# Path-aligned context fusion, quantised feed-forward, cross-attention and top-two routed experts

A Trainium2 kernel in raw Bass, and a series of changes to it. Each change is traced through the code, then its result is given.

The kernel runs in phases over 2048 rows held as 16 tiles of 128 in `m.x`. `align` finds a minimum-cost path with a 12-row `ring` of scans and walks it back hop by hop. `ffn` and `attention` are software pipelines: each engine's `pipeline` call issues its stages tile by tile with fixed lags, over buffers mostly paired by tile parity. `route` and `experts` sort rows into expert slots, fetch them by indirect DMA and add two weighted results per row. Inside a block, engines are ordered by semaphores, and most stages wait for counts derived from their tile number.

## The inputs

The reference program's inputs, by name, type and shape:

~~~text
x: float32 [8, 256, 256]
ctx_1024: float32 [8, 77, 256]
g_xattn: float32 [2]
g_ffn: float32 [2]
L0_ffn_ln1_g: float32 [256]
L0_ffn_ln1_b: float32 [256]
L0_ffn_w1: float32 [1024, 256]
L0_ffn_b1: float32 [1024]
L0_ffn_ln2_g: float32 [1024]
L0_ffn_ln2_b: float32 [1024]
L0_ffn_w2: float32 [256, 1024]
L0_ffn_b2: float32 [256]
L1_xattn_tab_g: float32 [256]
L1_xattn_tab_b: float32 [256]
L1_xattn_vid_g: float32 [256]
L1_xattn_vid_b: float32 [256]
L1_xattn_Wq: float32 [256, 768]
L1_xattn_Wk: float32 [256, 768]
L1_xattn_Wv: float32 [256, 768]
L1_xattn_q_g: float32 [768]
L1_xattn_q_b: float32 [768]
L1_xattn_k_g: float32 [768]
L1_xattn_k_b: float32 [768]
L1_xattn_Wo: float32 [768, 256]
L1_xattn_bo: float32 [256]
L1_ffn_W1: float32 [8, 256, 1024]
L1_ffn_b1: float32 [8, 1024]
L1_ffn_W2: float32 [8, 1024, 256]
L1_ffn_b2: float32 [8, 256]
L1_ffn_Wg: float32 [256, 8]
L1_ffn_bg: float32 [8]
~~~

## The kernel

This version passes the check below. Parts that the changes do not touch are left out, as marked.

~~~python
from contextlib import ExitStack
import concourse.bass as bass
from concourse import mybir
F32, F16, BF16 = mybir.dt.float32, mybir.dt.float16, mybir.dt.bfloat16
I32, U32 = mybir.dt.int32, mybir.dt.uint32
ALU = mybir.AluOpType
ACT = mybir.ActivationFunctionType
AX = mybir.AxisListType
P = 128
B, TQ, D = 8, 256, 256
S = 77
TILES = B * TQ // P
KD = D // P
HID = 1024
HT = HID // P
HEADS, DH = 12, 64
INNER = HEADS * DH
PAIRS = INNER // P
NE = 8
LN_EPS = 1e-5
BIG = 1e30
MAGIC = 12582912.0
CH, LAG = 4, 2
CW = TQ // CH
PADR = LAG * (CH - 1)
RING = 12
STEPS = -(-(S + PADR) // RING) * RING
DROWS = PADR + STEPS + (STEPS - S) % 2
GROUP = 4
SLOTS = (2 * B * TQ - NE) // P + NE
# ... lines 31 to 35 left out
    def take(self, parts, cols, dtype=F32, at=None):
        if at is not None:
            self.at = at
        words = cols if dtype in (F32, I32, U32) else cols // 2
        view = self.tensor[0:parts, self.at:self.at + words]
        self.at += words
        assert self.at <= self.tensor.shape[1], self.at
        return view if dtype == F32 else view.bitcast(dtype)
def bcast(vector, parts):
    return vector.rearrange("(o n) -> o n", o=1).broadcast_to([parts, vector.shape[0]])
def allocate(nc, ctx, m):
    def region(name, cols):
        return Region(ctx.enter_context(nc.sbuf_tensor(name, [P, cols], F32)))
    psum = ctx.enter_context(nc.psum_tensor("banks", [P, 8, 512], F32))
# ... lines 50 to 77 left out
def align(nc, ctx, m, a):
    def sem(name):
        return nc.alloc_semaphore(name)
    dist_dram = nc.dram_tensor("dist_dram", [B, DROWS, TQ], F32, kind="Internal").ap()
    cost_dram = nc.dram_tensor("cost_dram", [CH * B, STEPS, CW], F32, kind="Internal").ap()
    jump_dram = nc.dram_tensor("jump_dram", [B, S, TQ], F16, kind="Internal").ap()
# ... lines 84 to 129 left out
    NPAD = PADR // 2 + -(-(DROWS - PADR - S) // 2)
# ... lines 131 to 147 left out
    with nc.Block() as block:
# ... lines 149 to 431 left out
        def _(dve):
# ... lines 433 to 438 left out
            for q in range(4):
                dve.wait_ge(s_x[q], 16)
                for t in range(4 * q, 4 * q + 4):
                    dve.bn_stats(stats[:, t, :], m.x[:, t, :]).then_inc(s_st, 1)
                for t in range(4 * q, 4 * q + 4):
                    dve.wait_ge(s_st, t + 1)
                    dve.bn_aggr(mv[:, t, :], stats[:, t, :]).then_inc(s_mv, 1)
            dve.wait_ge(s_const, 4)
            def transposed_context(b):
# ... lines 448 to 450 left out
                dve.tensor_scalar(ctxT[b % 2], m.bank(2 + b % 2)[:, 0, 0:KD * S].rearrange("p (k s) -> p k s", k=KD),
                                  -2.0, None, ALU.mult).then_inc(s_cTc, 1)
            for q in range(4):
                dve.wait_ge(s_r, q + 1)
# ... lines 455 to 472 left out
                dve.reciprocal(sq[:, 2, :], sq[:, 1, :]).then_inc(s_rc, 1)
                dve.wait_ge(s_rc, b + 1)
                dve.wait_ge(s_a, b + 1)
                dve.tensor_tensor(sq[:, 0, :], sq[:, 0, :], sq[:, 2, :], ALU.mult).then_inc(s_ar, 1)
                dve.wait_ge(s_ar, b + 1)
                dve.tensor_tensor(drow[:, b, :], sq[:, 0, :], sq[:, 1, :], ALU.add).then_inc(s_dr, 1)
            dve.wait_ge(s_init, 6)
            dve.wait_ge(s_dist, 16 * CH)
            to_right = [(p - B) % (CH * B) for p in range(CH * B)]
            def step(base, u, turn_no, near):
                t = base + u
                start = isinstance(base, int) and u == 0
                prev, row = ring[:, (u - 1) % RING, :], ring[:, u, :]
                if not start:
                    dve.wait_ge(s_scan, t)
                    if not (isinstance(base, int) and u < 3):
                        dve.wait_ge(s_bnd, t - 2)
                dve.tensor_tensor(diag, prev[:, 1:CW + 1], prev[:, 0:CW], ALU.min).then_inc(s_min, 1)
                if not start:
                    dve.stream_shuffle(shifted[:, u % 2:u % 2 + 1], prev[:, CW:CW + 1], to_right).then_inc(s_shf, 1)
                dve.wait_ge(s_min, t + 1)
                if not (isinstance(base, int) and u < 2):
                    dve.wait_ge(s_bnd, t - 1)
                if u % GROUP == 0 and not isinstance(base, int):
                    dve.wait_ge(s_cost[u // GROUP], 16 * turn_no)
                dve.tensor_tensor_scan(row[:, 1:CW + 1], diag, near[:, u, :],
                                       first if start else row[:, 0:1], ALU.min, ALU.add).then_inc(s_scan, 1)
                if not start:
                    dve.wait_ge(s_shf, t)
                    dve.tensor_tensor(ring[:, (u + 1) % RING, 0:1], shifted[:, u % 2:u % 2 + 1], floor, ALU.max).then_inc(s_bnd, 1)
            for u in range(RING):
                step(0, u, 0, dist)
            with dve.Fori(1, STEPS // RING) as turn_no:
                near = dist[:, bass.ds(turn_no * RING, RING), :]
                for u in range(RING):
                    step(turn_no * RING, u, turn_no, near)
            for g in range(RING // GROUP):
                dve.wait_ge(s_cost[g], 16 * STEPS // RING)
            for buf in (cost, above):
                dve.memset(buf[:, :, 0:1], BIG).then_inc(s_cm, 1)
            dve.memset(above[0:1, :, 1:W1], BIG).then_inc(s_cm, 1)
            dve.wait_ge(s_cm, 3)
            dve.wait_ge(s_cl, 32 * CH)
            up, corner, left = above[:, :, 1:W1], above[:, :, 0:TQ], cost[:, :, 0:TQ]
            iota_b = m.iota[0:S, :].unsqueeze(1).to_broadcast([S, B, TQ])
            dve.tensor_tensor(best, up, corner, ALU.min).then_inc(s_F, 1)
            dve.tensor_tensor(turn, corner, up, ALU.is_le).then_inc(s_F, 1)
            dve.wait_ge(s_F, 1)
            dve.tensor_tensor(stay, left, best, ALU.is_ge).then_inc(s_F, 1)
# ... lines 522 to 525 left out
            dve.wait_ge(s_F, 5)
            for b in range(B):
                scan = dve.tensor_tensor_scan(jump[:, b, :], turn[:, b, :], turn[:, b, :], 0.0, ALU.max, ALU.max)
            scan.then_inc(s_F, 1)
            dve.wait_ge(s_F, 6)
            dve.tensor_copy(djump[:, :, 0:1], jump[:, :, 0:1]).then_inc(s_cm, 1)
            dve.tensor_tensor(djump[:, :, 1:TQ], jump[:, :, 1:TQ], jump[:, :, 0:TQ - 1], ALU.subtract)\
               .then_inc(s_F, 1)
            dve.wait_ge(s_djld, 16)
            HOPS = 19
            with dve.Fori(0, (S - 1) // HOPS) as n:
                low = n * -HOPS + (S - HOPS)
                rows, jumps = path[:, bass.ds(low, HOPS + 1)], djump_b[:, bass.ds(low, HOPS), :]
                for u in reversed(range(HOPS)):
                    dve.wait_ge(s_hop, n * HOPS + (HOPS - u))
                    dve.scalar_tensor_tensor(hopjunk, m.iota[0:B, :], rows[:, u + 1:u + 2], jumps[:, u, :],
                                             ALU.is_le, ALU.mult, accum_out=rows[:, u:u + 1]).then_inc(s_hop, 1)
def pipeline(eng, stages, count, head):
    assert head % 2 == 0
    depth = max(lag for _, lag in stages)
    def turn(k):
        for stage, lag in stages:
            if 0 <= k - lag < count:
                stage(k - lag, (k - lag) % 2)
    for k in range(head):
        turn(k)
    tail = max(head, (count - 2) // 2 * 2)
    if head < tail:
        with eng.Fori(head // 2, tail // 2) as i:
            for u in range(2):
                for stage, lag in stages:
                    stage(i * 2 + (u - lag), (u - lag) % 2)
    for k in range(tail, count + depth):
        turn(k)
# ... lines 560 to 570 left out
def ffn(nc, ctx, m, a):
    def sem(name):
        return nc.alloc_semaphore("f_" + name)
# ... lines 574 to 577 left out
    def pair(cols, dtype=F32, parts=P):
        return [arena.take(parts, cols, dtype) for _ in range(2)]
# ... lines 580 to 588 left out
    HEAD = 8
# ... lines 590 to 592 left out
    def work(t):
        return m.x[:, bass.ds(t, 1), :].rearrange("p t d -> p (t d)")
    with nc.Block() as block:
        @block.sync
        def _(sp):
            for dst, src in ((b1, a["L0_ffn_b1"]), (g2, a["L0_ffn_ln2_g"]), (c2, a["L0_ffn_ln2_b"]), (g1, a["L0_ffn_ln1_g"]),
                             (c1, a["L0_ffn_ln1_b"]), (b2, a["L0_ffn_b2"])):
                sp.dma_start(dst, bcast(src, P)).then_inc(q["ld"], 16)
            sp.dma_start(m.wa.rearrange("p (k n) -> p k n", k=KD),
                         a["L1_xattn_Wq"].rearrange("(k p) n -> p k n", p=P)).then_inc(m.ld_attn, 16)
            sp.dma_start(m.wb.rearrange("p (k n) -> p k n", k=PAIRS),
                         a["L1_xattn_Wo"].rearrange("(k p) n -> p k n", p=P)).then_inc(m.ld_attn, 16)
            for dst, src in ((m.qg, a["L1_xattn_q_g"]), (m.qb, a["L1_xattn_q_b"]), (m.vg, a["L1_xattn_vid_g"]),
                             (m.vb, a["L1_xattn_vid_b"]), (m.bo, a["L1_xattn_bo"])):
                sp.dma_start(dst, bcast(src, P)).then_inc(m.ld_attn, 16)
            sp.dma_start(m.early.tensor[:, :].rearrange("p (e k h) -> p e k h", e=NE, k=KD),
                         a["L1_ffn_W1"].rearrange("e (k p) h -> p e k h", p=P)).then_inc(m.ld_w1, 16)
        @block.gpsimd
        def _(pool):
            wait = Waits(pool, sem("tick_pool"))
            pool.memset(magic, MAGIC).then_inc(q["start"], 1)
            pool.memset(unmagic, -MAGIC).then_inc(q["start"], 1)
            def rstd1(t, p):
                wait(q["mv1"], t + 1, alone=True)
                wait(q["h"], t - 1, alone=True)
                pool.tensor_scalar(r1[p], mv1[p][:, 1:2], 1.0 + LN_EPS, LN_EPS * LN_EPS, ALU.mult,
                                   ALU.add).then_inc(q["v1"], 1)
                wait(q["v1"], t + 1)
                pool.tensor_tensor(r1[p], r1[p], m.power[:, 0:1], ALU.pow).then_inc(q["r1"], 1)
            def mean2(t, p):
                wait(q["g"], t + 1, alone=True)
                wait(q["t2"], t - 1, alone=True)
                pool.tensor_scalar(neg2[p], sum2[p], -1.0 / HID, None, ALU.mult).then_inc(q["neg2"], 1)
            def rstd2(t, p):
                wait(q["sq2"], t + 1, alone=True)
                wait(q["t2"], t - 1, alone=True)
                pool.tensor_scalar(r2[p], sq2[p], 1.0 / HID, LN_EPS, ALU.mult, ALU.add).then_inc(q["v2"], 1)
                wait(q["v2"], t + 1)
                pool.tensor_tensor(r2[p], r2[p], m.power[:, 0:1], ALU.pow).then_inc(q["r2"], 1)
            def affine2(t, p):
                wait(q["t2"], t + 1)
                pool.tensor_tensor(w[p], w[p], g2, ALU.mult).then_inc(q["n2"], 1)
                wait(q["n2"], t + 1)
                pool.tensor_tensor(w[p], w[p], c2, ALU.add).then_inc(q["h2"], 1)
            pipeline(pool, [(mean2, 3), (rstd2, 3), (rstd1, 0), (affine2, 4)], TILES, HEAD)
        @block.scalar
        def _(act):
            wait = Waits(act, sem("tick_act"))
            act.wait_ge(q["start"], 2)
            def scale1(t, p):
                wait(q["sc1"], t + 1)
                act.activation(h[p], h[p], ACT.Identity, bias=magic, scale=sc1[p]).then_inc(q["hr"], 1)
            def round1(t, p):
                wait(q["hr"], t + 1)
# ... lines 647 to 653 left out
            def gelu(t, p):
                wait(q["z"], t + 1)
                wait(q["neg2"], t - 1)
                act.activation(z[p], z[p], ACT.Gelu, accum_out=sum2[p]).then_inc(q["g"], 1)
            def square(t, p):
                wait(q["neg2"], t + 1)
                wait(q["v2"], t - 1)
                wait(q["sq2"], t)
                act.activation(junk, z[p], ACT.Square, bias=neg2[p], accum_out=sq2[p]).then_inc(q["sq2"], 1)
            def scale2(t, p):
                wait(q["sc2"], t + 1)
# ... lines 665 to 716 left out
        def _(dve):
            wait = Waits(dve, sem("tick_dve"))
            dve.wait_ge(q["ld"], 96)
            def path_mask(b):
# ... lines 721 to 724 left out
                dve.scalar_tensor_tensor(mask, m.iota[0:S, :], v1, half_mask, ALU.is_le, ALU.mult)\
                   .then_inc(q["mask"], 1)
            def next_mask(t, p):
                if p and not (isinstance(t, int) and t == TILES - 1):
                    wait(q["E"], t + 1)
                    path_mask((t + 1) // 2)
            def add_aligned(t, p):
                wait(q["E"], t + 1)
                dve.scalar_tensor_tensor(work(t), m.bank(0)[:, 0, 0:D], m.tanh[:, 0:1], work(t),
# ... lines 734 to 739 left out
            def quant(t, p, k, am, inv, sc, f, src, wscale):
# ... lines 741 to 745 left out
                dve.tensor_tensor(f[p], inv[p], wscale, ALU.mult).then_inc(q["f" + k], 1)
            def norm1(t, p):
                wait(q["r1"], t + 1)
                wait(q["hq"], t - 1)
                wait(q["z"], t - 1)
                dve.scalar_tensor_tensor(h[p], work(t), mv1[p][:, 0:1], g1, ALU.subtract, ALU.mult)\
                   .then_inc(q["t1"], 1)
                wait(q["t1"], t + 1)
                dve.scalar_tensor_tensor(h[p], h[p], r1[p], c1, ALU.mult, ALU.add).then_inc(q["h"], 1)
                wait(q["h"], t + 1)
                quant(t, p, "1", am1, inv1, sc1, f1, h[p], m.wscale[:, 0:1])
            def hidden(t, p):
                wait(q["Z"], t + 1)
                wait(q["f1"], t + 1)
                wait(q["t2"], t - 1)
                dve.scalar_tensor_tensor(z[p], m.bank(2 + 2 * p, 2).rearrange("p n j -> p (n j)"), f1[p], b1,
                                         ALU.mult, ALU.add).then_inc(q["z"], 1)
            def center2(t, p):
                wait(q["neg2"], t + 1)
                wait(q["sq2"], t + 1)
                wait(q["zq"], t - 1)
                wait(q["r2"], t + 1)
                dve.tensor_scalar(w[p], z[p], neg2[p], r2[p], ALU.add, ALU.mult).then_inc(q["t2"], 1)
            def range2(t, p):
                wait(q["h2"], t + 1)
                wait(q["f2"], t - 1)
                quant(t, p, "2", am2, inv2, sc2, f2, w[p], m.wscale[:, 1:2])
            def add_out(t, p):
                wait(q["Y"], t + 1)
                wait(q["f2"], t + 1)
                wait(q["x2"], t)
                dve.scalar_tensor_tensor(out1, m.bank(7)[:, 0, 0:D], f2[p], b2,
                                         ALU.mult, ALU.add).then_inc(q["y"], 1)
                wait(q["y"], t + 1)
                dve.scalar_tensor_tensor(work(t), out1, m.tanh[:, 2:3], work(t), ALU.mult, ALU.add)\
                   .then_inc(q["x2"], 1)
            path_mask(0)
            pipeline(dve, [(hidden, 3), (norm1, 1), (center2, 4), (add_aligned, 0), (next_mask, 0), (range2, 5),
                           (add_out, 6)], TILES, HEAD)
def cap(n):
    return min(n, TILES) if isinstance(n, int) else n
def attention(nc, ctx, m, a):
    def sem(name):
        return ctx.enter_context(nc.semaphore("a_" + name))
    arena = m.arena
    arena.at = 0
    def pair(cols):
        return [arena.take(P, cols) for _ in range(2)]
    h, hT = arena.take(P, D), arena.take(P, D)
    qn, qT, prob, o, oT = pair(INNER), pair(INNER), pair(HEADS * S), pair(INNER), pair(INNER)
    pT = arena.take(S, HEADS * P).rearrange("s (h j) -> s h j", h=HEADS)
    kb = arena.take(P, PAIRS * S).rearrange("p (i s) -> p i s", i=PAIRS)
    out1 = arena.take(P, D)
    st, mv, r = pair(6), pair(2), pair(1)
    spare = m.spare
    m.b2 = spare.take(P, NE * D).rearrange("p (e d) -> p e d", e=NE)
    m.logit = spare.take(P, TILES * NE).rearrange("p (t e) -> p t e", t=TILES)
    m.b1 = spare.take(NE * HT, P)
    wg = spare.take(P, KD * NE).rearrange("p (k e) -> p k e", k=KD)
    bg = spare.take(P, NE)
    y, yT = ([spare.take(P, D) for _ in range(2)] for _ in range(2))
    sty, mvy, ry = ([spare.take(P, n) for _ in range(2)] for n in (6, 2, 1))
    m.y_dram = nc.dram_tensor("y_dram", [TILES * P, D], F32, kind="Internal").ap()
    stq, mvq, rq, top, rden = pair(12), pair(2), pair(1), arena.take(P, HEADS), arena.take(P, HEADS)
    wq = m.wa.rearrange("p (k n) -> p k n", k=KD)
    wo = m.wb.rearrange("p (i n) -> p i n", i=PAIRS)
    HALF = INNER // 2
    HEAD = 10
    names = ("st mv v r t1 h xT hT q stq mvq vq rq qg qn qT qTc kb S top sub exp PT PTc PV rden o oT oTc out o1 x3 "
             "qscale ldg sty mvy vy ry y yp yT G lg").split()
    q = {n: sem(n) for n in names}
    st_y = [sem(f"st_y{p}") for p in range(2)]
    s_ps = m.bank(0, 2)[:, :, 0:HEADS // 2 * S]
    q_ps = m.bank(2, 2)[:, :, 0:HALF]
    t_ps = m.bank(4, 2)[:, :, 0:HALF]
    p_ps = m.bank(6, 2)[:, :, 0:HALF]
    PVW = DH + 1
    pv_ps = [m.bank(3)[:, 0, 0:6 * PVW].rearrange("p (h e) -> p h e", h=6),
             m.bank(2)[:, 0, 0:6 * PVW].rearrange("p (h e) -> p h e", h=6)]
    def work(t):
        return m.x[:, bass.ds(t, 1), :].rearrange("p t d -> p (t d)")
# ... lines 827 to 830 left out
    with nc.Block() as block:
        @block.sync
        def _(sp):
            wait = Waits(sp, sem("tick_sp"))
            for dst, src in ((wg, a["L1_ffn_Wg"].rearrange("(k p) e -> p k e", p=P)), (bg, bcast(a["L1_ffn_bg"], P)),
                             (m.b1, a["L1_ffn_b1"].rearrange("e (k p) -> (e k) p", p=P)),
                             (m.b2.rearrange("p e d -> p (e d)"), bcast(a["L1_ffn_b2"].rearrange("e d -> (e d)"), P))):
                sp.dma_start(dst, src).then_inc(q["ldg"], 16)
            def store(t, p):
                wait(q["y"], t + 1)
                sp.dma_start(m.y_dram[bass.ds(t * P, P), :], y[p]).then_inc(st_y[p], 16)
            pipeline(sp, [(store, 0)], TILES, 6)
            for p in range(2):
                sp.wait_ge(st_y[p], 16 * TILES // 2)
        @block.gpsimd
        def _(pool):
            wait = Waits(pool, sem("tick_pool"))
            def keys(b):
                pool.tensor_copy(kb, m.kT[:, :, bass.ds(b, 1), :].rearrange("p i b s -> p i (b s)"))\
                    .then_inc(q["kb"], 1)
            def rstd(t, p):
                wait(q["mv"], t + 1, alone=True)
                wait(q["h"], t - 1, alone=True)
                pool.tensor_scalar(r[p], mv[p][:, 1:2], 1.0 + LN_EPS, LN_EPS * LN_EPS, ALU.mult, ALU.add)\
                    .then_inc(q["v"], 1)
                wait(q["v"], t + 1)
                pool.tensor_tensor(r[p], r[p], m.power[:, 0:1], ALU.pow).then_inc(q["r"], 1)
            def rstd_q(t, p):
                wait(q["mvq"], t + 1, alone=True)
                wait(q["qn"], t - 1, alone=True)
                pool.tensor_scalar(rq[p], mvq[p][:, 1:2], LN_EPS, None, ALU.add).then_inc(q["vq"], 1)
                wait(q["vq"], t + 1)
                pool.tensor_tensor(rq[p], rq[p], m.power[:, 0:1], ALU.pow).then_inc(q["rq"], 1)
            def next_keys(t, p):
                if p and not (isinstance(t, int) and t == TILES - 1):
                    wait(q["S"], t + 1, alone=True)
                    keys((t + 1) // 2)
            def rstd_y(t, p):
                wait(q["mvy"], t + 1, alone=True)
                wait(q["y"], t - 1, alone=True)
                pool.tensor_scalar(ry[p], mvy[p][:, 1:2], LN_EPS, None, ALU.add).then_inc(q["vy"], 1)
                wait(q["vy"], t + 1)
                pool.tensor_tensor(ry[p], ry[p], m.power[:, 0:1], ALU.pow).then_inc(q["ry"], 1)
            keys(0)
            pipeline(pool, [(rstd, 0), (rstd_q, 2), (next_keys, 3), (rstd_y, 5)], TILES, HEAD)
        @block.scalar
        def _(act):
            wait = Waits(act, sem("tick_act"))
            def copy_x(t, p):
                wait(q["xT"], t + 1)
                wait(q["q"], t)
                act.activation(hT, m.bank(6)[:, 0, 0:D], ACT.Copy).then_inc(q["hT"], 1)
            def copy_q(t, p):
                wait(q["qT"], t + 1)
                wait(q["S"], t - 1)
                act.activation(halves(qT[p]), t_ps, ACT.Copy).then_inc(q["qTc"], 1)
            def exponent(t, p):
                wait(q["sub"], t + 1)
                act.activation(prob[p], prob[p], ACT.Exp).then_inc(q["exp"], 1)
            def copy_p(n):
                def stage(t, p):
                    wait(q["PT"], t * 2 + n + 1)
                    wait(q["PV"], t * 2 - 1 + n)
                    act.activation(halves(pT[:, 6 * n:6 * n + 6, :].rearrange("s h j -> s (h j)")), p_ps[0:S],
                                   ACT.Copy).then_inc(q["PTc"], 1)
                return stage
            def copy_o(t, p):
                wait(q["oT"], t + 1)
                wait(q["out"], t - 1)
                act.activation(halves(oT[p]), t_ps, ACT.Copy).then_inc(q["oTc"], 1)
            def copy_y(t, p):
                wait(q["yp"], t + 1)
                wait(q["xT"], cap(t + 6))
                wait(q["G"], t - 1)
                act.activation(yT[p], m.bank(6)[:, 0, D:2 * D], ACT.Copy).then_inc(q["yT"], 1)
# ... lines 906 to 908 left out
        def _(pe):
            wait = Waits(pe, sem("tick_pe"))
            pe.wait_ge(m.ld_attn, 112)
            def turn_x(t, p):
                wait(q["h"], t + 1)
                if isinstance(t, int):
                    wait(q["hT"], t)
                wait(q["PTc"], t * 2 - 4)
                for k in range(KD):
                    mm = pe.transpose(m.bank(6)[:, 0, k * P:(k + 1) * P], h[:, k * P:(k + 1) * P], m.ident)
                mm.then_inc(q["xT"], 1)
            def turn_y(t, p):
                wait(q["y"], t + 1)
                wait(q["yT"], t)
                wait(q["PTc"], cap(t + 3) * 2)
                for k in range(KD):
                    mm = pe.transpose(m.bank(6)[:, 0, D + k * P:D + (k + 1) * P], y[p][:, k * P:(k + 1) * P],
                                      m.ident)
                mm.then_inc(q["yp"], 1)
            def logits(t, p):
                if isinstance(t, int) and t == 0:
                    wait(q["ldg"], 64)
                wait(q["yT"], t + 1)
                wait(q["qg"], cap(t + 6))
                wait(q["o"], cap(t + 3) * 2)
                wait(q["lg"], t)
# ... lines 935 to 938 left out
            def query(t, p):
                wait(q["hT"], t + 1)
                if isinstance(t, int):
                    wait(q["qg"], t)
                wait(q["o"], t * 2 - 4)
                for n in range(2):
# ... lines 945 to 948 left out
            def turn_q(t, p):
                wait(q["qn"], t + 1)
                if isinstance(t, int):
                    wait(q["qTc"], t)
                wait(q["oTc"], t - 2)
                for i in range(PAIRS):
                    mm = pe.transpose(t_ps[:, i // 3, i % 3 * P:(i % 3 + 1) * P], qn[p][:, i * P:(i + 1) * P],
                                      m.ident)
                mm.then_inc(q["qT"], 1)
            def scores(t, p):
                b = (t - p) // 2
                wait(q["qTc"], t + 1)
                wait(q["kb"], b + 1)
                wait(q["sub"], t)
                for i in range(HEADS):
                    rows = slice(i % 2 * DH, (i % 2 + 1) * DH)
                    mm = pe.matmul(s_ps[:, i % 2, i // 2 * S:(i // 2 + 1) * S],
                                   qT[p][rows, i // 2 * P:(i // 2 + 1) * P], kb[rows, i // 2, :],
                                   start=True, stop=True)
                mm.then_inc(q["S"], 1)
            def turn_p(n):
                def stage(t, p):
                    wait(q["exp"], t + 1)
                    if not n:
                        wait(q["hT"], cap(t + 3))
                        wait(q["yT"], t - 2)
                    wait(q["PTc"], t * 2 + n)
                    for i in range(6):
                        j = 6 * n + i
                        mm = pe.transpose(p_ps[0:S, i // 3, i % 3 * P:(i % 3 + 1) * P],
                                          prob[p][:, j * S:(j + 1) * S], m.ident)
                    mm.then_inc(q["PT"], 1)
                return stage
            def turn_o(t, p):
                wait(q["o"], t * 2 + 2)
                wait(q["qTc"], cap(t + 3))
                for i in range(PAIRS):
                    mm = pe.transpose(t_ps[:, i // 3, i % 3 * P:(i % 3 + 1) * P], o[p][:, i * P:(i + 1) * P],
                                      m.ident)
                mm.then_inc(q["oT"], 1)
            def output(t, p):
                wait(q["oTc"], t + 1)
                wait(q["qg"], cap(t + 4))
                for i in range(PAIRS):
                    mm = pe.matmul(m.bank(2)[:, 0, 0:D], oT[p][:, i * P:(i + 1) * P], wo[:, i, :],
                                   start=(i == 0), stop=(i == PAIRS - 1))
                mm.then_inc(q["out"], 1)
            def values(n):
                def stage(t, p):
                    b = (t - p) // 2
                    wait(q["PTc"], t * 2 + n + 1)
                    wait(q["qg"], cap(t + 3))
                    if n:
                        wait(q["o1"], t)
                        wait(q["lg"], t - 2)
                    for i in range(6):
                        mm = pe.matmul(pv_ps[n][:, i, :], pT[:, 6 * n + i, :],
                                       m.v[:, bass.ds(b, 1), 2 * i + n, :].rearrange("s b e -> s (b e)"),
                                       start=True, stop=True)
                    mm.then_inc(q["PV"], 1)
                return stage
            pipeline(pe, [(turn_y, 7), (turn_x, 2), (turn_q, 3), (turn_p(0), 4), (query, 2), (turn_o, 5), (scores, 3),
                          (turn_p(1), 4), (logits, 7), (output, 5), (values(0), 4), (values(1), 4)],
                     TILES, HEAD)
        @block.vector
        def _(dve):
            wait = Waits(dve, sem("tick_dve"))
            dve.wait_ge(m.ld_attn, 112)
            dve.tensor_scalar(m.qg, m.qg, DH ** -0.5, None, ALU.mult).then_inc(q["qscale"], 1)
            dve.tensor_scalar(m.qb, m.qb, DH ** -0.5, None, ALU.mult).then_inc(q["qscale"], 1)
            dve.wait_ge(q["qscale"], 2)
            def stats(t, p):
                wait(q["mv"], t - 1, alone=True)
                dve.bn_stats(st[p], work(t)).then_inc(q["st"], 1)
                wait(q["st"], t + 1, alone=True)
                wait(q["r"], t - 1, alone=True)
                dve.bn_aggr(mv[p], st[p]).then_inc(q["mv"], 1)
            def norm(t, p):
                wait(q["r"], t + 1)
                wait(q["xT"], t)
                dve.scalar_tensor_tensor(h, work(t), mv[p][:, 0:1], m.vg, ALU.subtract, ALU.mult)\
                   .then_inc(q["t1"], 1)
                wait(q["t1"], t + 1)
                dve.scalar_tensor_tensor(h, h, r[p], m.vb, ALU.mult, ALU.add).then_inc(q["h"], 1)
            def query_stats(t, p):
                wait(q["q"], t + 1)
                wait(q["mvq"], t - 1)
                for n in range(2):
                    dve.bn_stats(stq[p][:, 6 * n:6 * n + 6], q_ps[:, n, :]).then_inc(q["stq"], 1)
                wait(q["stq"], t * 2 + 2, alone=True)
                wait(q["rq"], t - 1, alone=True)
                dve.bn_aggr(mvq[p], stq[p]).then_inc(q["mvq"], 1)
                wait(q["mvq"], t + 1)
                wait(q["qT"], t - 1)
                dve.scalar_tensor_tensor(halves(qn[p]), q_ps, mvq[p][:, 0:1], halves(m.qg), ALU.subtract,
                                         ALU.mult).then_inc(q["qg"], 1)
            def query_norm(t, p):
                wait(q["rq"], t + 1)
                wait(q["qg"], t + 1)
                dve.scalar_tensor_tensor(qn[p], qn[p], rq[p], m.qb, ALU.mult, ALU.add).then_inc(q["qn"], 1)
            def shift(t, p):
                s4 = s_ps.rearrange("p n (h s) -> p n h s", s=S)
                wait(q["S"], t + 1)
                wait(q["sub"], t)
                dve.tensor_reduce(top.rearrange("p (n h) -> p n h", n=2), s4, AX.X, ALU.max).then_inc(q["top"], 1)
                wait(q["top"], t + 1)
                wait(q["PT"], t * 2 - 2)
                dve.tensor_tensor(prob[p].rearrange("p (n h s) -> p n h s", n=2, s=S), s4,
                                  top.rearrange("p (n h) -> p n h", n=2).unsqueeze(3)
                                  .to_broadcast([P, 2, 6, S]), ALU.subtract).then_inc(q["sub"], 1)
            def average(t, p):
                for n in range(2):
                    wait(q["PV"], t * 2 + n + 1)
                    wait(q["o"], t * 2 + n - 1)
                    dve.reciprocal(rden[:, 6 * n:6 * n + 6], pv_ps[n][:, :, DH]).then_inc(q["rden"], 1)
                    wait(q["rden"], t * 2 + n + 1)
                    wait(q["oT"], t - 1)
                    dve.tensor_tensor(o[p].rearrange("p (h n e) -> p n h e", n=2, e=DH)[:, n],
                                      pv_ps[n][:, :, 0:DH],
                                      rden[:, 6 * n:6 * n + 6].unsqueeze(2).to_broadcast([P, 6, DH]),
                                      ALU.mult).then_inc(q["o"], 1)
            def add_out(t, p):
                wait(q["out"], t + 1)
                wait(q["x3"], t)
                dve.tensor_tensor(out1, m.bank(2)[:, 0, 0:D], m.bo, ALU.add).then_inc(q["o1"], 1)
                wait(q["o1"], t + 1)
                dve.scalar_tensor_tensor(work(t), out1, m.tanh[:, 1:2], work(t), ALU.mult, ALU.add)\
                   .then_inc(q["x3"], 1)
            def stats_y(t, p):
                wait(q["x3"], t + 1, alone=True)
                wait(q["mvy"], t - 1, alone=True)
                dve.bn_stats(sty[p], work(t)).then_inc(q["sty"], 1)
                wait(q["sty"], t + 1, alone=True)
                wait(q["ry"], t - 1, alone=True)
                dve.bn_aggr(mvy[p], sty[p]).then_inc(q["mvy"], 1)
            def norm_y(t, p):
                wait(q["ry"], t + 1)
                wait(q["yp"], t - 1)
                wait(st_y[p], t * 8 - p * 8)
                dve.tensor_scalar(y[p], work(t), mvy[p][:, 0:1], ry[p], ALU.subtract, ALU.mult)\
                   .then_inc(q["y"], 1)
            def keep_logits(t, p):
                if isinstance(t, int) and t == 0:
                    wait(q["ldg"], 64)
                wait(q["G"], t + 1)
                wait(q["out"], cap(t + 3))
                dve.tensor_tensor(tile(m.logit, t), m.bank(2)[:, 0, D:D + NE], bg, ALU.add).then_inc(q["lg"], 1)
            pipeline(dve, [(stats, 0), (query_stats, 2), (norm, 1), (query_norm, 2), (norm_y, 6), (shift, 3),
                           (add_out, 5), (keep_logits, 7), (average, 4), (stats_y, 5)], TILES, HEAD)
def route(nc, ctx, m, a):
    def sem(name):
        return ctx.enter_context(nc.semaphore("r_" + name))
    TE, COPIES = TILES * NE, 2 * TILES
    arena = m.arena
    m.weight = arena.take(P, COPIES, at=0).rearrange("p (c t) -> p c t", c=2)
    m.place = arena.take(P, COPIES, U32).rearrange("p (t c) -> p t c", c=2)
    m.token = arena.take(P, SLOTS + 1, U32)
    m.expert = arena.take(P, SLOTS + 1, I32)
# ... lines 1107 to 1113 left out
    def per_tile():
        return arena.take(P, TILES)
# ... lines 1116 to 1130 left out
        def _(sp):
            for e in range(NE):
                sp.dma_start(m.late.tensor[:, e * HT * D:(e + 1) * HT * D].rearrange("p (k d) -> p k d", k=HT),
                             a["L1_ffn_W2"][e].rearrange("(k p) d -> p k d", p=P)).then_inc(m.ld_w2[e], 16)
        @block.gpsimd
        def _(pool):
            pool.memset(ones, 1.0).then_inc(q["const"], 1)
            pool.memset(one, 1.0).then_inc(q["const"], 1)
            pool.wait_ge(q["const"], 2)
            pool.affine_select(out=upper, in_=ones, compare_op=ALU.is_ge, fill=0.0, base=-1,
                               pattern=[[1, P]], channel_multiplier=-1).then_inc(q["const"], 1)
            pool.iota(tokens, [[P, TILES]], base=0, channel_multiplier=1,
                      allow_small_or_imprecise_dtypes=True).then_inc(q["const"], 1)
        @block.scalar
        def _(act):
            act.wait_ge(q["b1T"], 1)
            act.activation(m.b1T.rearrange("p e k -> p (e k)"), m.bank(4)[:, 0, 0:NE * HT], ACT.Copy)\
               .then_inc(q["b1T"], 1)
            act.wait_ge(q["soft"], 2)
            act.activation(prob, prob, ACT.Exp).then_inc(q["e"], 1)
            act.wait_ge(q["soft"], 17)
            act.activation(gap, gap, ACT.Exp).then_inc(q["e"], 1)
        @block.tensor
        def _(pe):
            pe.transpose(m.bank(4)[:, 0, 0:NE * HT], m.b1, m.ident[0:NE * HT, 0:NE * HT]).then_inc(q["b1T"], 1)
            pe.wait_ge(q["const"], 4)
            pe.wait_ge(q["route"], 2)
            pe.matmul(m.bank(5)[:, 0, 0:TE], upper, both.rearrange("p t e -> p (t e)"), start=True, stop=False)
            for t in range(TILES - 1):
                n = TILES - 1 - t
                mm = pe.matmul(m.bank(5)[:, 0, (t + 1) * NE:TE].rearrange("p (t e) -> p t e", e=NE), ones,
                               both[:, t:t + 1, :].to_broadcast([P, n, NE]), start=False, stop=(t == TILES - 2))
            mm.then_inc(q["pe"], 1)
            pe.matmul(m.bank(6)[:, 0, 0:NE], one, used, start=True, stop=True).then_inc(q["pe"], 1)
            pe.wait_ge(q["onehot"], 3)
            for n in range(COPIES):
                mm = pe.matmul(m.bank(7)[:, 0, 0:SLOTS], onlane[:, n, :], inslot[:, n, :],
                               start=(n == 0), stop=(n == COPIES - 1))
            mm.then_inc(q["pe"], 1)
# ... lines 1170 to 1268 left out
def experts(nc, ctx, m, a):
    def sem(name):
        return ctx.enter_context(nc.semaphore("e_" + name))
    arena = m.arena
    arena.at = m.routed_end
    def pair(cols, dtype=F32):
        return [arena.take(P, cols, dtype) for _ in range(2)]
# ... lines 1276 to 1280 left out
    out_dram = nc.dram_tensor("results_dram", [SLOTS * P, D], F32, kind="Internal").ap()
# ... lines 1282 to 1292 left out
        def _(sp):
            wait = Waits(sp, sem("tick_sp"))
            def store(s, p):
                wait(q["res"], s + 1)
                sp.dma_start(out_dram[bass.ds(s * P, P), :], result[p]).then_inc(stored[p], 16)
            pipeline(sp, [(store, 0)], SLOTS, 6)
            sp.wait_ge(stored[0], 16 * ((SLOTS + 1) // 2))
            sp.wait_ge(stored[1], 16 * (SLOTS // 2))
        @block.gpsimd
        def _(pool):
            wait = Waits(pool, sem("tick_pool"))
            def fetch(s, p):
                wait(q["xT"], s - 1, alone=True)
                pool.tensor_copy(col[p], m.token[:, bass.ds(s, 1)]).then_inc(q["col"], 1)
                wait(q["col"], s + 1, alone=True)
                pool.indirect_dma_start(xs[p], None, m.y_dram, bass.IndirectOffsetOnAxis(ap=col[p], axis=0))\
                    .then_inc(ld[p], 16)
            pipeline(pool, [(fetch, 0)], SLOTS, 6)
        @block.scalar
        def _(act):
            wait = Waits(act, sem("tick_act"))
            def copy_x(s, p):
                wait(q["xT"], s + 1)
                wait(q["H"], s)
                act.activation(xT, m.bank(0)[:, 0, 0:D], ACT.Copy).then_inc(q["xTc"], 1)
            def copy_h(s, p):
                wait(q["H"], s + 1)
                wait(q["T"], s)
                act.activation(h.rearrange("p (n j) -> p n j", n=2), h_ps, ACT.Copy).then_inc(q["h"], 1)
            pipeline(act, [(copy_h, 3), (copy_x, 2)], SLOTS, 6)
# ... lines 1323 to 1365 left out
        def _(dve):
            wait = Waits(dve, sem("tick_dve"))
            of = {}
            def load(s, p):
                of[0] = expert_of(dve, s)
            def bias(s, p):
                wait(q["T"], s + 1)
                wait(q["Y"], s)
                b1 = m.b1T[:, bass.ds(of[0], 1), :].rearrange("p e k -> p (e k)").unsqueeze(2)
                dve.tensor_tensor(hT.rearrange("p (k j) -> p k j", k=HT), t_ps, b1.to_broadcast([P, HT, P]),
                                  ALU.add).then_inc(q["b"], 1)
                wait(q["b"], s + 1)
                dve.tensor_scalar(hT, hT, 0.0, None, ALU.max).then_inc(q["hT"], 1)
            def keep(s, p):
                wait(q["Y"], s + 1)
                wait(stored[p], s * 8 - p * 8)
                dve.tensor_tensor(result[p], m.bank(5)[:, 0, 0:D],
                                  m.b2[:, bass.ds(of[0], 1), :].rearrange("p e d -> p (e d)"), ALU.add)\
                   .then_inc(q["res"], 1)
            pipeline(dve, [(load, 3), (bias, 3), (keep, 3)], SLOTS, 6)
    out_t = a["out"].rearrange("b (h p) d -> p (b h) d", p=P)
    def work(t):
        return m.x[:, bass.ds(t, 1), :].rearrange("p t d -> p (t d)")
    with nc.Block() as block:
        @block.gpsimd
        def _(pool):
            wait = Waits(pool, sem("tick_pool2"))
            def fetch(t, p):
                wait(q["x2"], t - 1, alone=True)
                pool.tensor_copy(cols[p], m.place[:, bass.ds(t, 1), :].rearrange("p t c -> p (t c)"))\
                    .then_inc(q["cols"], 1)
                wait(q["cols"], t + 1, alone=True)
                for c in range(2):
                    pool.indirect_dma_start(mine[c][p], None, out_dram,
                                            bass.IndirectOffsetOnAxis(ap=cols[p][:, c:c + 1], axis=0))\
                        .then_inc(fetched[c][p], 16)
            pipeline(pool, [(fetch, 0)], TILES, 6)
        @block.vector
        def _(dve):
            wait = Waits(dve, sem("tick_dve2"))
            def add(t, p):
                wait(fetched[0][p], t * 8 - p * 8 + 16)
                dve.scalar_tensor_tensor(work(t), mine[0][p], m.weight[:, 0, bass.ds(t, 1)], work(t), ALU.mult,
                                         ALU.add).then_inc(q["x1"], 1)
                wait(q["x1"], t + 1)
                wait(fetched[1][p], t * 8 - p * 8 + 16)
                dve.scalar_tensor_tensor(work(t), mine[1][p], m.weight[:, 1, bass.ds(t, 1)], work(t), ALU.mult,
                                         ALU.add).then_inc(q["x2"], 1)
            pipeline(dve, [(add, 0)], TILES, 6)
        @block.sync
        def _(sp):
            for n in range(8):
                sp.wait_ge(q["x2"], 2 * n + 2)
                sp.dma_start(out_t[:, 2 * n:2 * n + 2, :], m.x[:, 2 * n:2 * n + 2, :]).then_inc(s_out, 16)
            sp.wait_ge(s_out, 16 * 8)
def build(nc, a):
    with ExitStack() as ctx:
        m = Memory()
        allocate(nc, ctx, m)
        m.ld_attn = ctx.enter_context(nc.semaphore("ld_attn"))
        m.ld_w1 = ctx.enter_context(nc.semaphore("ld_w1"))
        m.ld_w2 = [ctx.enter_context(nc.semaphore(f"ld_w2_{e}")) for e in range(NE)]
# ... lines 1428 to 1435 left out
_INS = ["x", "ctx_1024", "g_xattn", "g_ffn", "L0_ffn_ln1_g", "L0_ffn_ln1_b", "L0_ffn_w1", "L0_ffn_b1",
# ... lines 1437 to 1440 left out
def kernel(**inputs):
# ... lines 1442 to 1446 left out
    for name in _INS:
        array = np.ascontiguousarray(inputs[name])
        arrays[f"in_{name}_dram"] = array
        a[name] = nc.dram_tensor(f"in_{name}_dram", array.shape, mybir.dt.from_np(array.dtype),
                                 kind="ExternalInput").ap()
    a["out"] = nc.dram_tensor("out_dram", [B, TQ, D], F32, kind="ExternalOutput").ap()
# ... lines 1453 to 1456 left out
~~~

## The check

Each version is built for the chip and then run in the instruction-level simulator with its race detector on. The run must end, and the outputs must be finite and agree with the reference within bounds. A version can fail by a data race (a PSUM bank conflict among them), a semaphore race, a deadlock, NaN or inf, wrong values, a read of memory that it has not written, or a refusal by the build. The simulator fills memory that was never written with NaN and refuses most reads of bytes that still belong to an earlier tile.

## Change 1, to the kernel above

~~~diff
--- before.py
+++ after.py
@@ -479,7 +479,7 @@
             dve.wait_ge(s_init, 6)
             dve.wait_ge(s_dist, 16 * CH)
             to_right = [(p - B) % (CH * B) for p in range(CH * B)]
-            def step(base, u, turn_no, near):
+            def step(base, u, turn_no=0):
                 t = base + u
                 start = isinstance(base, int) and u == 0
                 prev, row = ring[:, (u - 1) % RING, :], ring[:, u, :]
@@ -495,17 +495,16 @@
                     dve.wait_ge(s_bnd, t - 1)
                 if u % GROUP == 0 and not isinstance(base, int):
                     dve.wait_ge(s_cost[u // GROUP], 16 * turn_no)
-                dve.tensor_tensor_scan(row[:, 1:CW + 1], diag, near[:, u, :],
+                dve.tensor_tensor_scan(row[:, 1:CW + 1], diag, dist[:, bass.ds(t, 1), :].rearrange("p t w -> p (t w)"),
                                        first if start else row[:, 0:1], ALU.min, ALU.add).then_inc(s_scan, 1)
                 if not start:
                     dve.wait_ge(s_shf, t)
                     dve.tensor_tensor(ring[:, (u + 1) % RING, 0:1], shifted[:, u % 2:u % 2 + 1], floor, ALU.max).then_inc(s_bnd, 1)
             for u in range(RING):
-                step(0, u, 0, dist)
+                step(0, u)
             with dve.Fori(1, STEPS // RING) as turn_no:
-                near = dist[:, bass.ds(turn_no * RING, RING), :]
                 for u in range(RING):
-                    step(turn_no * RING, u, turn_no, near)
+                    step(turn_no * RING, u, turn_no)
             for g in range(RING // GROUP):
                 dve.wait_ge(s_cost[g], 16 * STEPS // RING)
             for buf in (cost, above):
@@ -532,14 +531,15 @@
             dve.tensor_tensor(djump[:, :, 1:TQ], jump[:, :, 1:TQ], jump[:, :, 0:TQ - 1], ALU.subtract)\
                .then_inc(s_F, 1)
             dve.wait_ge(s_djld, 16)
-            HOPS = 19
+            HOPS = 4
             with dve.Fori(0, (S - 1) // HOPS) as n:
-                low = n * -HOPS + (S - HOPS)
-                rows, jumps = path[:, bass.ds(low, HOPS + 1)], djump_b[:, bass.ds(low, HOPS), :]
-                for u in reversed(range(HOPS)):
-                    dve.wait_ge(s_hop, n * HOPS + (HOPS - u))
-                    dve.scalar_tensor_tensor(hopjunk, m.iota[0:B, :], rows[:, u + 1:u + 2], jumps[:, u, :],
-                                             ALU.is_le, ALU.mult, accum_out=rows[:, u:u + 1]).then_inc(s_hop, 1)
+                for u in range(HOPS):
+                    here = n * -HOPS + (S - 1 - u)
+                    dve.wait_ge(s_hop, n * HOPS + (u + 1))
+                    dve.scalar_tensor_tensor(hopjunk, m.iota[0:B, :], path[:, bass.ds(here + 1, 1)],
+                                             djump_b[:, bass.ds(here, 1), :].rearrange("p i j -> p (i j)"),
+                                             ALU.is_le, ALU.mult,
+                                             accum_out=path[:, bass.ds(here, 1)]).then_inc(s_hop, 1)
 def pipeline(eng, stages, count, head):
     assert head % 2 == 0
     depth = max(lag for _, lag in stages)
@@ -630,11 +630,12 @@
                 wait(q["v2"], t + 1)
                 pool.tensor_tensor(r2[p], r2[p], m.power[:, 0:1], ALU.pow).then_inc(q["r2"], 1)
             def affine2(t, p):
-                wait(q["t2"], t + 1)
-                pool.tensor_tensor(w[p], w[p], g2, ALU.mult).then_inc(q["n2"], 1)
+                wait(q["t2"], t + 1, alone=True)
+                wait(q["r2"], t + 1, alone=True)
+                pool.tensor_scalar(w[p], w[p], r2[p], None, ALU.mult).then_inc(q["n2"], 1)
                 wait(q["n2"], t + 1)
                 pool.tensor_tensor(w[p], w[p], c2, ALU.add).then_inc(q["h2"], 1)
-            pipeline(pool, [(mean2, 3), (rstd2, 3), (rstd1, 0), (affine2, 4)], TILES, HEAD)
+            pipeline(pool, [(affine2, 4), (rstd1, 0), (mean2, 3), (rstd2, 3)], TILES, HEAD)
         @block.scalar
         def _(act):
             wait = Waits(act, sem("tick_act"))
~~~

The change indexes `dist` by `t` inside `step`, runs the hop loop four hops per turn with dynamic offsets, makes `affine2` scale `w[p]` by `r2[p]` in place of `g2`, and reorders the pool stages. Two things are to be checked: whether `here` covers the same rows of `path` and `djump_b` in the same order, and whether `w[p]` reaches `range2` scaled exactly once by `r2` and once by `g2`.

`S` is 77, so `dve.Fori(0, (S - 1) // HOPS)` now makes 19 turns of 4 hops, 76 in all. `here = n * -HOPS + (S - 1 - u)` runs 76, 75, 74, 73, then 72, down to 76 - 72 - 3 = 1. The old loop wrote index `low + u`, with `low` 58, 39, 20, 1 and `u` falling from 18 to 0: also 76 to 1. Both read `path` one column above the write and `djump_b` at the written index, and both wait on `s_hop` for 1 to 76. The rows and their order are kept.

`center2` is outside the diff. It still issues `dve.tensor_scalar(w[p], z[p], neg2[p], r2[p], ALU.add, ALU.mult)`, so the pool receives (z + neg2)·r2. The new `affine2` issues `pool.tensor_scalar(w[p], w[p], r2[p], None, ALU.mult)` and then adds `c2`. `range2` therefore gets (z + neg2)·r2·r2 + c2.

The removed line was the one that applied `g2`. The load of `L0_ffn_ln2_g` still fills it, but no printed line reads it. The second norm has one factor too many and one missing, and this goes through `add_out` into `work(t)`.

Verdict: it gives wrong values.

Result: the version gave wrong values.

~~~text
output 0 (8, 256, 256): relative error 4.636e-01 (under 2e-2 is asked for); farthest at (5, 89, 24): 2.5730819702148438 for -1.1515538692474365
~~~

## Change 2, to the kernel above

~~~diff
--- before.py
+++ after.py
@@ -532,14 +532,15 @@
             dve.tensor_tensor(djump[:, :, 1:TQ], jump[:, :, 1:TQ], jump[:, :, 0:TQ - 1], ALU.subtract)\
                .then_inc(s_F, 1)
             dve.wait_ge(s_djld, 16)
-            HOPS = 19
+            HOPS = 4
             with dve.Fori(0, (S - 1) // HOPS) as n:
-                low = n * -HOPS + (S - HOPS)
-                rows, jumps = path[:, bass.ds(low, HOPS + 1)], djump_b[:, bass.ds(low, HOPS), :]
-                for u in reversed(range(HOPS)):
-                    dve.wait_ge(s_hop, n * HOPS + (HOPS - u))
-                    dve.scalar_tensor_tensor(hopjunk, m.iota[0:B, :], rows[:, u + 1:u + 2], jumps[:, u, :],
-                                             ALU.is_le, ALU.mult, accum_out=rows[:, u:u + 1]).then_inc(s_hop, 1)
+                for u in range(HOPS):
+                    here = n * -HOPS + (S - 1 - u)
+                    dve.wait_ge(s_hop, n * HOPS + (u + 1))
+                    dve.scalar_tensor_tensor(hopjunk, m.iota[0:B, :], path[:, bass.ds(here + 1, 1)],
+                                             djump_b[:, bass.ds(here, 1), :].rearrange("p i j -> p (i j)"),
+                                             ALU.is_le, ALU.mult,
+                                             accum_out=path[:, bass.ds(here, 1)]).then_inc(s_hop, 1)
 def pipeline(eng, stages, count, head):
     assert head % 2 == 0
     depth = max(lag for _, lag in stages)
~~~

The change runs the hop loop four hops per turn instead of nineteen and addresses `path` and `djump_b` through a dynamic offset `here` for each hop. Two things are to be checked: whether `here` takes the same row indices in the same descending order, each within the buffers, and whether each wait on `s_hop` covers the write of the `path` element that the hop reads.

`S` is 77 and `HOPS` is 4, so `dve.Fori(0, (S - 1) // HOPS)` makes 19 turns, 76 hops. `here` is 76 - 4n - u: 76 to 73 in the first turn and 4 to 1 in the last. The old slices gave `low + u` with `low` 58, 39, 20, 1 and `u` from 18 down to 0, which is 76 to 1 with no gap. `djump_b` is read at `here`, rows 76 to 1, and `path` at `here + 1`, columns 77 to 2. The old loop touched exactly these extremes, so every access stays inside the buffers.

Hop number k = 4n + u + 1 waits `s_hop` for `n * HOPS + (u + 1)`, which is k. Each hop increments once, so the loop itself has supplied k - 1, and one count is left for the start value in column 77, whose lines are untouched.

After the first hop, the element read is the `accum_out` of hop k - 1 on the same engine. The Trainium skill, on the page "VectorE: DVE Perf Modes", says that the pipeline drain does not make such a read safe and that a semaphore does. The wait for k is that semaphore, and the same chain orders reuse of `hopjunk`.

Verdict: it passes the check.

Result: the version passed the check.

## Change 3, on top of change 2

This one passes the check and is taken as given; a later change starts from it.

~~~diff
--- before.py
+++ after.py
@@ -479,7 +479,7 @@
             dve.wait_ge(s_init, 6)
             dve.wait_ge(s_dist, 16 * CH)
             to_right = [(p - B) % (CH * B) for p in range(CH * B)]
-            def step(base, u, turn_no, near):
+            def step(base, u, turn_no=0):
                 t = base + u
                 start = isinstance(base, int) and u == 0
                 prev, row = ring[:, (u - 1) % RING, :], ring[:, u, :]
@@ -495,17 +495,16 @@
                     dve.wait_ge(s_bnd, t - 1)
                 if u % GROUP == 0 and not isinstance(base, int):
                     dve.wait_ge(s_cost[u // GROUP], 16 * turn_no)
-                dve.tensor_tensor_scan(row[:, 1:CW + 1], diag, near[:, u, :],
+                dve.tensor_tensor_scan(row[:, 1:CW + 1], diag, dist[:, bass.ds(t, 1), :].rearrange("p t w -> p (t w)"),
                                        first if start else row[:, 0:1], ALU.min, ALU.add).then_inc(s_scan, 1)
                 if not start:
                     dve.wait_ge(s_shf, t)
                     dve.tensor_tensor(ring[:, (u + 1) % RING, 0:1], shifted[:, u % 2:u % 2 + 1], floor, ALU.max).then_inc(s_bnd, 1)
             for u in range(RING):
-                step(0, u, 0, dist)
+                step(0, u)
             with dve.Fori(1, STEPS // RING) as turn_no:
-                near = dist[:, bass.ds(turn_no * RING, RING), :]
                 for u in range(RING):
-                    step(turn_no * RING, u, turn_no, near)
+                    step(turn_no * RING, u, turn_no)
             for g in range(RING // GROUP):
                 dve.wait_ge(s_cost[g], 16 * STEPS // RING)
             for buf in (cost, above):
@@ -626,16 +625,17 @@
                 pool.tensor_scalar(neg2[p], sum2[p], -1.0 / HID, None, ALU.mult).then_inc(q["neg2"], 1)
             def rstd2(t, p):
                 wait(q["sq2"], t + 1, alone=True)
-                wait(q["t2"], t - 1, alone=True)
+                wait(q["h2"], t - 1, alone=True)
                 pool.tensor_scalar(r2[p], sq2[p], 1.0 / HID, LN_EPS, ALU.mult, ALU.add).then_inc(q["v2"], 1)
                 wait(q["v2"], t + 1)
                 pool.tensor_tensor(r2[p], r2[p], m.power[:, 0:1], ALU.pow).then_inc(q["r2"], 1)
             def affine2(t, p):
-                wait(q["t2"], t + 1)
-                pool.tensor_tensor(w[p], w[p], g2, ALU.mult).then_inc(q["n2"], 1)
+                wait(q["t2"], t + 1, alone=True)
+                wait(q["r2"], t + 1, alone=True)
+                pool.tensor_scalar(w[p], w[p], r2[p], None, ALU.mult).then_inc(q["n2"], 1)
                 wait(q["n2"], t + 1)
                 pool.tensor_tensor(w[p], w[p], c2, ALU.add).then_inc(q["h2"], 1)
-            pipeline(pool, [(mean2, 3), (rstd2, 3), (rstd1, 0), (affine2, 4)], TILES, HEAD)
+            pipeline(pool, [(affine2, 4), (rstd1, 0), (mean2, 3), (rstd2, 3)], TILES, HEAD)
         @block.scalar
         def _(act):
             wait = Waits(act, sem("tick_act"))
@@ -765,8 +765,7 @@
                 wait(q["neg2"], t + 1)
                 wait(q["sq2"], t + 1)
                 wait(q["zq"], t - 1)
-                wait(q["r2"], t + 1)
-                dve.tensor_scalar(w[p], z[p], neg2[p], r2[p], ALU.add, ALU.mult).then_inc(q["t2"], 1)
+                dve.scalar_tensor_tensor(w[p], z[p], neg2[p], g2, ALU.add, ALU.mult).then_inc(q["t2"], 1)
             def range2(t, p):
                 wait(q["h2"], t + 1)
                 wait(q["f2"], t - 1)
@@ -781,7 +780,7 @@
                 dve.scalar_tensor_tensor(work(t), out1, m.tanh[:, 2:3], work(t), ALU.mult, ALU.add)\
                    .then_inc(q["x2"], 1)
             path_mask(0)
-            pipeline(dve, [(hidden, 3), (norm1, 1), (center2, 4), (add_aligned, 0), (next_mask, 0), (range2, 5),
+            pipeline(dve, [(hidden, 3), (norm1, 1), (range2, 5), (center2, 4), (add_aligned, 0), (next_mask, 0),
                            (add_out, 6)], TILES, HEAD)
 def cap(n):
     return min(n, TILES) if isinstance(n, int) else n
~~~

## Change 4, on top of change 3

~~~diff
--- before.py
+++ after.py
@@ -765,7 +765,8 @@
                 wait(q["neg2"], t + 1)
                 wait(q["sq2"], t + 1)
                 wait(q["zq"], t - 1)
-                dve.scalar_tensor_tensor(w[p], z[p], neg2[p], g2, ALU.add, ALU.mult).then_inc(q["t2"], 1)
+                wait(q["r2"], t + 1)
+                dve.tensor_scalar(w[p], z[p], neg2[p], r2[p], ALU.add, ALU.mult).then_inc(q["t2"], 1)
             def range2(t, p):
                 wait(q["h2"], t + 1)
                 wait(q["f2"], t - 1)
~~~

The change makes `center2` wait on `r2` and write `w[p]` as `z[p]` plus `neg2[p]`, multiplied by `r2[p]` in place of `g2`. Two things are to be checked: whether the added wait on `r2` is always met by an `rstd2` that does not itself depend on this `center2`, and whether `w[p]` after `affine2` carries one factor of `r2` and one of `g2`.

`center2` of tile t sits in vector turn t + 4 and now waits `wait(q["r2"], t + 1)`. The pool issues `rstd2` of tile t in its turn t + 3, after `sq2` reaches t + 1 and `h2` reaches t - 1. That `h2` count comes from `affine2` of tile t - 2, which waited for `center2` of tile t - 2. `affine2` of tile t - 1, ahead of it in pool turn t + 3, needs `center2` of tile t - 1, from vector turn t + 3. None of these needs `center2` of tile t, so the wait is met. The `h2` wait also keeps `r2[p]` intact for both readers.

`center2` now stores (z + neg2)·r2 in `w[p]`. `affine2`, unchanged from the version it starts from, issues `pool.tensor_scalar(w[p], w[p], r2[p], None, ALU.mult)` and adds `c2`. The result is (z + neg2)·r2·r2 + c2.

The replaced line held the only printed read of `g2`. The gain loaded from `L0_ffn_ln2_g` is never applied, and the row scale is applied twice. `range2` quantises that `w[p]`, and `add_out` adds what follows from it to `work(t)`.

Verdict: it gives wrong values.

Result: the version gave wrong values.

~~~text
output 0 (8, 256, 256): relative error 4.636e-01 (under 2e-2 is asked for); farthest at (5, 89, 24): 2.5730834007263184 for -1.1515542268753052
~~~

## Change 5, to the kernel above

~~~diff
--- before.py
+++ after.py
@@ -794,8 +794,8 @@
     h, hT = arena.take(P, D), arena.take(P, D)
     qn, qT, prob, o, oT = pair(INNER), pair(INNER), pair(HEADS * S), pair(INNER), pair(INNER)
     pT = arena.take(S, HEADS * P).rearrange("s (h j) -> s h j", h=HEADS)
-    kb = arena.take(P, PAIRS * S).rearrange("p (i s) -> p i s", i=PAIRS)
-    out1 = arena.take(P, D)
+    kb = arena.take(P, PAIRS * 2 * S).rearrange("p (i n s) -> p i n s", i=PAIRS, n=2)
+    out1 = m.spare.take(P, D)
     st, mv, r = pair(6), pair(2), pair(1)
     spare = m.spare
     m.b2 = spare.take(P, NE * D).rearrange("p (e d) -> p e d", e=NE)
@@ -811,7 +811,7 @@
     wo = m.wb.rearrange("p (i n) -> p i n", i=PAIRS)
     HALF = INNER // 2
     HEAD = 10
-    names = ("st mv v r t1 h xT hT q stq mvq vq rq qg qn qT qTc kb S top sub exp PT PTc PV rden o oT oTc out o1 x3 "
+    names = ("st mv v r t1 h xT hT k0 q stq mvq vq rq qg qn qT qTc kb S top sub exp PT PTc PV rden o oT oTc out o1 x3 "
              "qscale ldg sty mvy vy ry y yp yT G lg").split()
     q = {n: sem(n) for n in names}
     st_y = [sem(f"st_y{p}") for p in range(2)]
@@ -846,8 +846,12 @@
         def _(pool):
             wait = Waits(pool, sem("tick_pool"))
             def keys(b):
-                pool.tensor_copy(kb, m.kT[:, :, bass.ds(b, 1), :].rearrange("p i b s -> p i (b s)"))\
-                    .then_inc(q["kb"], 1)
+                for n in range(2):
+                    rows = slice(n * DH, (n + 1) * DH)
+                    pool.tensor_copy(kb[rows, :, n, :],
+                                     m.kT[rows, :, bass.ds(b, 1), :].rearrange("p i b s -> p i (b s)"))\
+                        .then_inc(q["kb"], 1)
+                    wait(q["kb"], b * 2 + n + 1, alone=True)
             def rstd(t, p):
                 wait(q["mv"], t + 1, alone=True)
                 wait(q["h"], t - 1, alone=True)
@@ -871,6 +875,8 @@
                 pool.tensor_scalar(ry[p], mvy[p][:, 1:2], LN_EPS, None, ALU.add).then_inc(q["vy"], 1)
                 wait(q["vy"], t + 1)
                 pool.tensor_tensor(ry[p], ry[p], m.power[:, 0:1], ALU.pow).then_inc(q["ry"], 1)
+            pool.memset(kb, 0.0).then_inc(q["k0"], 1)
+            pool.wait_ge(q["k0"], 1)
             keys(0)
             pipeline(pool, [(rstd, 0), (rstd_q, 2), (next_keys, 3), (rstd_y, 5)], TILES, HEAD)
         @block.scalar
@@ -958,12 +964,11 @@
             def scores(t, p):
                 b = (t - p) // 2
                 wait(q["qTc"], t + 1)
-                wait(q["kb"], b + 1)
+                wait(q["kb"], b * 2 + 2)
                 wait(q["sub"], t)
-                for i in range(HEADS):
-                    rows = slice(i % 2 * DH, (i % 2 + 1) * DH)
-                    mm = pe.matmul(s_ps[:, i % 2, i // 2 * S:(i // 2 + 1) * S],
-                                   qT[p][rows, i // 2 * P:(i // 2 + 1) * P], kb[rows, i // 2, :],
+                for i in range(PAIRS):
+                    mm = pe.matmul(s_ps[:, i // 3, i % 3 * 2 * S:(i % 3 + 1) * 2 * S],
+                                   qT[p][:, i * P:(i + 1) * P], kb[:, i, :, :].rearrange("p n s -> p (n s)"),
                                    start=True, stop=True)
                 mm.then_inc(q["S"], 1)
             def turn_p(n):
@@ -1063,7 +1068,7 @@
                     dve.reciprocal(rden[:, 6 * n:6 * n + 6], pv_ps[n][:, :, DH]).then_inc(q["rden"], 1)
                     wait(q["rden"], t * 2 + n + 1)
                     wait(q["oT"], t - 1)
-                    dve.tensor_tensor(o[p].rearrange("p (h n e) -> p n h e", n=2, e=DH)[:, n],
+                    dve.tensor_tensor(o[p].rearrange("p (n h e) -> p n h e", n=2, e=DH)[:, n],
                                       pv_ps[n][:, :, 0:DH],
                                       rden[:, 6 * n:6 * n + 6].unsqueeze(2).to_broadcast([P, 6, DH]),
                                       ALU.mult).then_inc(q["o"], 1)
@@ -1071,6 +1076,7 @@
                 wait(q["out"], t + 1)
                 wait(q["x3"], t)
                 dve.tensor_tensor(out1, m.bank(2)[:, 0, 0:D], m.bo, ALU.add).then_inc(q["o1"], 1)
+            def add_x(t, p):
                 wait(q["o1"], t + 1)
                 dve.scalar_tensor_tensor(work(t), out1, m.tanh[:, 1:2], work(t), ALU.mult, ALU.add)\
                    .then_inc(q["x3"], 1)
@@ -1093,8 +1099,8 @@
                 wait(q["G"], t + 1)
                 wait(q["out"], cap(t + 3))
                 dve.tensor_tensor(tile(m.logit, t), m.bank(2)[:, 0, D:D + NE], bg, ALU.add).then_inc(q["lg"], 1)
-            pipeline(dve, [(stats, 0), (query_stats, 2), (norm, 1), (query_norm, 2), (norm_y, 6), (shift, 3),
-                           (add_out, 5), (keep_logits, 7), (average, 4), (stats_y, 5)], TILES, HEAD)
+            pipeline(dve, [(stats, 0), (norm_y, 6), (norm, 1), (query_stats, 2), (query_norm, 2), (shift, 3),
+                           (add_out, 5), (keep_logits, 7), (average, 4), (add_x, 5), (stats_y, 5)], TILES, HEAD)
 def route(nc, ctx, m, a):
     def sem(name):
         return ctx.enter_context(nc.semaphore("r_" + name))
~~~

The change zeroes a `kb` with two column halves per pair, scores each pair in one full-partition matmul, writes `o` in another head order, moves `out1` to `spare` and splits off `add_x`. Two things are to be checked: whether the `memset` and copies of `kb` are complete before `scores` reads it, and whether `values` pairs each head of `pT` with the same head of `m.v`.

`pool.memset(kb, 0.0)` increments `k0`, and `pool.wait_ge(q["k0"], 1)` stands before `keys(0)`. The Trainium skill, on the page "GPSIMD Engine Reference", says that a Pool instruction completes only when all eight cores have finished, so the copies meet a fully zeroed buffer. `keys` increments `kb` twice per batch, and `scores` waits for `b * 2 + 2`. Later batches overwrite only the same two quarters, after `next_keys` has waited on `S`, so the zeros stay. This place holds.

`scores` puts head 2i + n in slot 2i + n: bank `i // 3`, columns from `i % 3 * 2 * S`, half `n`. `shift` and `turn_p` keep that order, so `pT[:, j, :]` is head j. `values` multiplies `pT[:, 6 * n + i, :]` by `m.v` at `2 * i + n`, an index that suited the old layout, where matmul `i` went to bank `i % 2`.

The two indices agree only when i = 5n, for heads 0 and 11. With `n` = 0 and `i` = 1, head 1's weights meet head 2's values; with `n` = 1 and `i` = 0, head 6's meet head 1's. `average` stores these as block 6n + i, so ten of twelve heads of `o` are wrong.

Verdict: it gives wrong values.

Result: the version gave wrong values.

~~~text
output 0 (8, 256, 256): relative error 5.253e-01 (under 2e-2 is asked for); farthest at (6, 135, 135): -5.261579990386963 for -1.2564958333969116
~~~
